# A change to a kernel

A Trainium2 kernel in raw Bass. Each change is traced through the code before it is run; then its result is given, and at the end why.

## The inputs

The reference program's inputs, by name, type and shape:

~~~text
x: float32 [2, 512, 128]
ctx_768: float32 [2, 154, 96]
L0_attn_w_attn: float32 [128, 384]
L0_attn_w_proj: float32 [128, 128]
L0_attn_lambda_q1: float32 [4]
L0_attn_lambda_q2: float32 [4]
L0_attn_lambda_k1: float32 [4]
L0_attn_lambda_k2: float32 [4]
L0_attn_gamma: float32 [8]
L0_xattn_Wq: float32 [128, 1024]
L0_xattn_Wk: float32 [96, 1024]
L0_xattn_Wv: float32 [96, 1024]
L0_xattn_Wo: float32 [1024, 128]
L0_xattn_bo: float32 [128]
L0_ffn_Wr: float32 [128, 8]
L0_ffn_br: float32 [8]
L0_ffn_Wi: float32 [8, 128, 512]
L0_ffn_bi: float32 [8, 512]
L0_ffn_Wg: float32 [8, 128, 512]
L0_ffn_bg: float32 [8, 512]
L0_ffn_Wo: float32 [8, 512, 128]
L0_ffn_bo: float32 [8, 128]
L0_ffn_gamma: float32 [8, 128]
L0_ffn_beta: float32 [8, 128]
~~~

## The kernel

This version passes the check below. Parts that the changes do not touch are left out, as marked.

~~~python
from contextlib import ExitStack
import numpy as np
import concourse.bass as bass
from concourse import mybir
F32 = mybir.dt.float32
F32R = mybir.dt.float32r
BF16 = mybir.dt.bfloat16
I32 = mybir.dt.int32
ALU = mybir.AluOpType
ACT = mybir.ActivationFunctionType
AX = mybir.AxisListType
P = 128
NB, TB, D = 2, 512, 128
T = NB * TB
QT, NT = TB // P, T // P
HD = 4
SH = D // HD
GH = 4
NG = SH // GH
STEPS = NB * NG
# ... lines 21 to 27 left out
XH, XD, KC, DE = 16, 64, 154, 96
XCOLS = XH * KC
XT = -(-XCOLS // P)
XPAD = XT * P
HPC = 3
XCH = -(-XH // HPC)
FOLD_RING = [6, 7, 5, 4]
# ... lines 35 to 44 stand in the diff
V_GROUPS = -(-XT // 3)
NE, F = 8, 512
FT = F // P
MAX_SLOTS = [(3, (0, 1)), (3, (2, 3)), (0, (0, 1, 2, 3)), (2, (0, 1)), (2, (2, 3)), (1, (0, 1, 2, 3))]
ROWS_SLOT = 2
SLOTS = len(MAX_SLOTS)
SLOT_AT = {0: 0, 1: 1, 3: 2, 4: 3, 6: 4, 8: 5}
PAIRS = 8
# ... lines 53 to 55 left out
SCORE_UNITS = []
for _h in (0, 2):
    SCORE_UNITS += [(0, (_h,)), (1, (_h,)), (0, (_h + 1,)), (1, (_h + 1,)), (2, (_h, _h + 1))]
UNITS = len(SCORE_UNITS)
DIAGONAL_DONE = [SCORE_UNITS.index((0, (_h,))) + 1 for _h in range(GH)]
# ... lines 61 to 70 stand in the diff
for _i in range(-2, STEPS - 2):
# ... lines 72 to 77 stand in the diff
for _k in range(XT):
    _banks = [h // HPO for h in segments(_k)]
    OUTPUT_RUNS.append([(_banks.index(c), _banks.count(c), c) for c in sorted(set(_banks))])
OUTPUT_LAST = [max(k for k in range(XT) if c in [h // HPO for h in segments(k)]) for c in range(XOB)]
def decoder_layer(nc, A, out):
    ctx = ExitStack()
    with ctx:
        def sb(name, shape, dt=F32):
            return ctx.enter_context(nc.sbuf_tensor(name, shape, dt))
        def sem(name):
            return ctx.enter_context(nc.semaphore(name))
# ... lines 89 to 97 left out
        ident = cut(columns, 0, P)
# ... lines 99 to 110 left out
        x_tok = sb("x_tok", [P, NT, D])
        scaled_proj = sb("scaled_proj", [P, D])
        lam = sb("lam", [P, 8])
        small = sb("small", [P, 6, NT * XH])
# ... lines 115 to 124 left out
        stacks = sb("stacks", [P, 4, 2, TB], BF16)
# ... lines 126 to 147 left out
        wqT = sb("wqT", [P, XH // 2, D])
        attn = wqT[:, :, :].rearrange("p a b -> p (a b)").rearrange("p (s i c) -> p s i c", s=STEPS, i=QT)
# ... lines 150 to 152 left out
        turned = [outputs[:, T + TB * b:T + TB * (b + 1)] for b in range(NB)]
        attn_rms = outputs[:, 0:T].rearrange("p (n c) -> p n c", n=NT)
# ... lines 155 to 160 left out
        x1 = sb("x1", [P, NT, D])
# ... lines 162 to 166 left out
        x1T = sb("x1T", [P, 2, T], F32R)
# ... lines 168 to 182 left out
        xneg_rows = sb("xneg_rows", [32, NB, TB], BF16)
        rec = small[:, 5, 0:2 * XH].rearrange("p (n h) -> p n h", n=2)
        duo = [ctx.enter_context(nc.psum_tensor(f"duo{n}", [P, 2, TB], F32)) for n in range(2)]
        bank = [duo[n // 2][:, n % 2, :] for n in range(4)]
        bank += [ctx.enter_context(nc.psum_tensor(f"bank{n}", [P, TB], F32))[:, :] for n in range(4, 8)]
        scratch = nc.dram_tensor("scratch", [NB * D * COMBOS, 2, TB], BF16, kind="Internal").ap()
        S = {n: sem(n) for n in (
# ... lines 190 to 192 left out
            "xproj_taken", "final_ready", "head_inv_done", "head_scaled", "head_done", "qk_ready", "v_ready",
            "v_copied", "high_ready", "parts_ready", "kt_ready", "kt_copied", "fold_ready", "fold_high",
            "fold_low", "max_ready", "slot_free", "neg_high", "neg_low", "rows_ready", "rows_copied",
            "st_ready", "exp_done", "masked", "v_staged", "pv_done", "ot_copied", "otr_done", "head_taken",
            "vb_ready", "vb_copied", "attn_ready", "attnT_ready", "attnT_copied", "proj_ready", "x1_ready",
            "x1T_ready", "x1T_high", "x1T_low", "dve_step", "lam_exp", "lam_in", "xmax_ready", "xmax_taken",
            "xneg_done", "xrows_ready", "xrows_copied", "xst_ready", "xexp_done", "xpv_ready", "xnorm_done",
            "xtr_ready", "xtr_copied", "xproj_ready", "x2_ready", "x2T_ready", "x2T_high", "x2T_low",
# ... lines 201 to 207 stand in the diff
        w_loaded = [sem(f"w_loaded{n}") for n in range(2)]
        block = ctx.enter_context(nc.Block())
        def has(n):
            return 0 <= n < STEPS
        BODIES = range(-2, STEPS + 2)
        def turned_pair(i):
            return (i - 3) // 2 if i >= 3 and i % 2 else None
        def turn_home(i):
# ... lines 216 to 221 stand in the diff
            sp.dma_start(xT[:, 0:TB], A["xT"][:, 0:TB]).then_inc(S["loaded_x"], 16)
            sp.dma_start(xT[:, TB:T], A["xT"][:, TB:T]).then_inc(S["loaded_x1"], 16)
            sp.dma_start(ctx_pad[0:DE, :, P:P + KC], A["ctxT"]).then_inc(S["loaded_cross"], 16)
            sp.dma_start(wk, A["wk"]).then_inc(S["loaded_cross"], 16)
            rows = scratch.rearrange("(b p c) o t -> b o p c t", b=NB, c=COMBOS)
            sp.wait_ge(S["consts_ready"], 2)
            def write(b, o, first, step, n, source, done):
                sp.dma_start(rows[b, o][:, first:first + step * (n - 1) + 1:step, :],
                             source.unsqueeze(1).broadcast_to([P, n, TB])).then_inc(done, 16)
            for b in range(NB):
                for o, source in enumerate((zeros_b, ones_b)):
                    write(b, o, SHIFT_ROW, 1, SHIFT_ROWS, source, S["written0"])
            sp.dma_start(wqT[:, :, :], A["wqT"].rearrange("(a p) d -> p a d", p=P)).then_inc(S["loaded_wq"], 16)
            def write_parts(b):
                sp.wait_ge(S["parts_ready"], 4 * (b + 1))
                for o, table in enumerate((Q_ROWS, K_ROWS)):
# ... lines 238 to 253 left out
            sp.wait_ge(S["written0"], writes + 16 * 2 * NB)
# ... lines 255 to 257 left out
            for i in BODIES:
# ... lines 259 to 264 left out
                if has(i + 3):
                    if i > 0:
                        sp.wait_ge(S["st_ready"], UNITS * i)
# ... lines 268 to 275 left out
            sp.wait_ge(S["st_ready"], UNITS * STEPS)
# ... lines 277 to 290 left out
            sp.wait_ge(S["v_staged"], STEPS)
# ... lines 292 to 294 left out
            sp.wait_ge(S["xpv_ready"], NT * XOB)
# ... lines 296 to 302 left out
        def _(act):
# ... lines 304 to 310 left out
            for b in range(NB):
                act.wait_ge(S["v_ready"], b + 1)
                nc.scalar.copy(v_all[:, b * NG:(b + 1) * NG, :, :].rearrange("p g j d -> p j g d"),
                               bank[4 + b].rearrange("p (j g d) -> p j g d", j=QT, g=NG)).then_inc(S["v_copied"], 1)
            act.dma_start(x_tok[:, :, :], A["x"].rearrange("(n p) d -> p n d", p=P)).then_inc(S["loaded_tok"], 16)
            act.dma_start(wo[:, :, :], A["wo"].rearrange("(k p) d -> p k d", p=P)).then_inc(S["loaded_tok"], 16)
            act.dma_start(gamma_beta[:, :], A["gamma_beta"]).then_inc(S["loaded_tok"], 16)
            for n in range(XH // 2):
# ... lines 319 to 321 left out
                for half in range(2):
                    own = slice(XD * half, XD * (half + 1))
                    nc.scalar.copy(kT[own, 2 * n + half, :], bank[FOLD_RING[n % 4]][own, 0:NB * KC]).then_inc(S["kt_copied"], 1)
            act.wait_ge(S["lam_in"], 1)
            nc.scalar.activation(lam[:, 2:4], lam[:, 0:2], ACT.Exp).then_inc(S["lam_exp"], 1)
            for n in range(NB * XCH):
                b, c = divmod(n, XCH)
                to, w = fold_heads(0, b, c)
                act.wait_ge(S["fold_ready"], n + 1)
                nc.scalar.activation(to, bank[FOLD_RING[n % 4]][:, 0:w * KC].rearrange("p (h s) -> p h s", h=w), ACT.Copy,
                                     scale=0.125).then_inc(S["fold_high"], 1)
            def copy_cross_v(n):
                b, g = divmod(n, V_GROUPS)
# ... lines 335 to 354 stand in the diff
                    act.wait_ge(S["otr_done"], pair - 1)
                nc.scalar.copy(out_t[pair % 2][:, :], bank[6]).then_inc(S["ot_copied"], 1)
            for i in BODIES:
                pair = turned_pair(i)
                if has(i):
                    if i >= 2:
                        act.wait_ge(S["pv_done"], i - 1)
                    if pair is not None:
                        take_out(pair)
                    for u, (part, heads) in enumerate(SCORE_UNITS):
                        act.wait_ge(S["st_ready"], UNITS * i + u + 1)
                        source = bank[EXP_RING[(UNITS * i + u) % 3]]
                        if part < 2:
                            to = pr[i % 2][:, heads[0], TB * part:TB * (part + 1)]
                        else:
                            to = pr[i % 2][:, heads[0]:heads[0] + 2, 2 * TB:HEAD_COLS]
                            source = source.rearrange("p (h t) -> p h t", h=2)
                        nc.scalar.activation(to, source, ACT.Exp).then_inc(S["exp_done"], 1)
                        beside(i, u)
# ... lines 374 to 390 stand in the diff
                    act.wait_ge(S["xpv_ready"], QT * XOB * b)
                for k in range(XT):
                    act.wait_ge(S["xst_ready"], XT * b + k + 1)
                    nc.scalar.activation(xprobs[:, k, :], bank[SCORE_RING[(XT * b + k) % 3]],
                                         ACT.Exp).then_inc(S["xexp_done"], 1)
                    if b == 0 and k == TURN_AT:
                        copy_turned(1)
                    if b == 0 and k == X1T_AT:
                        copy_x1T(1)
                    if b == 1 and k == X2T_AT:
                        copy_x2T(0)
                for t in range(QT):
                    n = QT * b + t
                    for half in range(2):
                        act.wait_ge(S["xtr_ready"], 2 * n + half + 1)
                        nc.scalar.copy(xattnT[:, n % 2, 4 * half:4 * half + 4, :],
# ... lines 407 to 409 left out
            act.wait_ge(S["xpv_ready"], NT * XOB)
# ... lines 411 to 428 left out
            for half in range(2):
                act.wait_ge(S["coefT_ready"], half + 1)
                nc.scalar.copy(coefT[half], bank[6 + half][0:2 * NE, :]).then_inc(S["coefT_copied"], 1)
            to = out.rearrange("(n p) d -> p n d", p=P)
            for half in range(2):
                own = slice(half * QT, (half + 1) * QT)
                act.wait_ge(S["final_ready"], half + 1)
                act.dma_start(to[:, own, :], weighted[:, own, :]).then_inc(S["stored"], 16)
        @block.gpsimd
        def _(pool):
# ... lines 439 to 442 left out
            for n, (region, value) in enumerate(pads):
                nc.gpsimd.memset(region, value).then_inc(S["pads_ready"], 1)
                pool.wait_ge(S["pads_ready"], n + 1)
            for n, (region, value) in enumerate(((ones_b, 1.0), (zeros_b, 0.0))):
# ... lines 447 to 450 left out
            pool.wait_ge(S["v_copied"], NB)
            for i in range(STEPS):
                if i >= 2:
                    pool.wait_ge(S["pv_done"], i - 1)
                at = 16 * (i % 2)
                nc.gpsimd.tensor_copy(v_now[:, i % 2, :, :, at:at + 8],
                                      v_all[:, i, :, :].rearrange("p j (h d) -> p j h d", h=2)).then_inc(S["v_staged"], 1)
                for h in range(GH):
                    pool.wait_ge(S["exp_done"], UNITS * i + DIAGONAL_DONE[h])
# ... lines 460 to 465 stand in the diff
                if e >= 2:
                    pool.wait_ge(S["up_ready"], 4 * FT * (e - 1))
                for m in range(2):
# ... lines 469 to 473 left out
            def residual(e, half):
                n = 2 * e + half
                if half == 0:
                    pool.wait_ge(S[f"rows_loaded{e % 2}"], 16 * (e // 2 + 1))
                    nc.gpsimd.tensor_tensor(rows_e[:, e % 2, 1, :], rows_e[:, e % 2, 1, :], rows_e[:, e % 2, 1, :],
                                            ALU.add).then_inc(S["rows2_ready"], 1)
                    pool.wait_ge(S["rows2_ready"], e + 1)
                if n >= 2:
                    pool.wait_ge(S["down_taken"], n - 1)
                nc.gpsimd.tensor_tensor(xres[:, half, :].rearrange("p (n d) -> p n d", n=QT),
                                        x2d[:, half * QT:(half + 1) * QT, :],
                                        rows_e[:, e % 2, 1:2, :].broadcast_to([P, QT, D]),
                                        ALU.add).then_inc(S["xres_ready"], 1)
            def accumulate(e):
                pool.wait_ge(S["weighted_ready"], e + 1)
                for half in range(2):
# ... lines 490 to 492 left out
                    nc.gpsimd.tensor_tensor(acc[:, own, :], x2[:, own, :] if e == 0 else acc[:, own, :],
                                            weighted[:, own, :], ALU.add).then_inc(S["acc_done"], 1)
            split(0)
            pool.wait_ge(S["xst_ready"], NB * XT)
            pool.wait_ge(S["xpv_ready"], NT * XOB)
# ... lines 498 to 510 left out
        def _(dve):
            count = [0]
            def link(ins):
                count[0] += 1
                ins.then_inc(S["dve_step"], 1)
                dve.wait_ge(S["dve_step"], count[0])
            def rsqrt(y, v, tmp):
                link(nc.vector.tensor_scalar(tmp.bitcast(I32), v.bitcast(I32), 1, None, ALU.logical_shift_right))
                link(nc.vector.tensor_scalar(y.bitcast(I32), tmp.bitcast(I32), -1.0, float(0x5F3759DF),
                                             ALU.mult, ALU.add))
                for _ in range(3):
                    link(nc.vector.tensor_tensor(tmp, y, y, ALU.mult))
                    link(nc.vector.scalar_tensor_tensor(out=tmp, in0=tmp, scalar=-0.5, in1=v, op0=ALU.mult, op1=ALU.mult))
                    link(nc.vector.scalar_tensor_tensor(out=y, in0=tmp, scalar=1.5, in1=y, op0=ALU.add, op1=ALU.mult))
            def statistics(src, tiles, mv, stats):
                for t in range(tiles):
                    ins = nc.vector.bn_stats(stats[:, t, :], src[:, t, :])
                    if t == tiles - 1:
                        link(ins)
                for t in range(tiles):
# ... lines 531 to 547 stand in the diff
                    own = slice(b * TB, (b + 1) * TB)
                    n = 2 * b + o
                    dve.wait_ge(S["high_ready"], n + 1)
                    link(nc.vector.scalar_tensor_tensor(out=rest[:, o, :], in0=bank[n], scalar=[0.25, 1.0][o],
                                                        in1=parts[:, o, 0, own], op0=ALU.mult, op1=ALU.subtract))
# ... lines 553 to 557 left out
            nc.vector.tensor_scalar(bgh[:, :, :], bg, 0.5, None, ALU.mult).then_inc(S["bgh_ready"], 1)
            lv = lambdas
            link(nc.vector.tensor_tensor(small[:, 0, 0:8].rearrange("p (a d) -> p a d", a=2), lv[:, :, 0, :],
                                         lv[:, :, 1, :], ALU.mult))
            nc.vector.tensor_reduce(lam[:, 0:2], small[:, 0, 0:8].rearrange("p (a d) -> p a d", a=2), AX.X,
                                    ALU.add).then_inc(S["lam_in"], 1)
            link(nc.vector.tensor_scalar(scaled_proj[:, :], w_proj, gamma_col, 1.0 - LAMBDA_INIT,
                                         ALU.mult, ALU.mult))
            dve.wait_ge(S["lam_exp"], 1)
            link(nc.vector.tensor_tensor(lam[:, 4:5], lam[:, 3:4], lam[:, 2:3], ALU.subtract))
            link(nc.vector.tensor_scalar(lam[:, 5:6], lam[:, 4:5], -LAMBDA_INIT, None, ALU.add))
# ... lines 569 to 579 left out
            def head_math(pair, home):
# ... lines 581 to 585 left out
                nc.vector.tensor_scalar(odd, odd, lam[:, 5:6], None, ALU.mult).then_inc(S["head_scaled"], 1)
                dve.wait_ge(S["head_scaled"], pair + 1)
                nc.vector.tensor_tensor(head_val[:, :, :], o[:, :, 0:8],
                                        head_inv[:, :].unsqueeze(2).broadcast_to([P, 2 * QT * GH, 8]),
                                        ALU.mult).then_inc(S["head_taken"], 1)
                val = head_val[:, :, :].rearrange("p (m two e) d -> p two e m d", two=2, e=2)
                dve.wait_ge(S["head_taken"], pair + 1)
                nc.vector.tensor_tensor(attn[:, 2 * pair:2 * pair + 2, :, :].rearrange("p s i (h d) -> p s (i h) d", h=2),
                                        val[:, 0], val[:, 1], ALU.add).then_inc(S["head_done"], 1)
# ... lines 595 to 599 left out
            def take_slot(i, n):
                s = i + 2
                home = duo[RING.index(("max", SLOTS * s + n)) % 2]
# ... lines 603 to 606 left out
                dve.wait_ge(S["max_ready"], SLOTS * s + n + 1)
# ... lines 608 to 613 left out
                nc.vector.tensor_reduce(neg_max[:, s % 2, heads[0]:heads[-1] + 1, qt], source, AX.X, ALU.max,
                                        negate=True).then_inc(S["slot_free"], 1)
            def body(i):
                pair = turned_pair(i)
                for u in range(UNITS):
                    if has(i + 2) and u in SLOT_AT:
                        take_slot(i, SLOT_AT[u])
                        if i == -2:
# ... lines 622 to 635 stand in the diff
                    s = i + 2
                    m = neg_max[:, s % 2, :, :]
                    dve.wait_ge(S["slot_free"], SLOTS * (s + 1))
                    nc.vector.tensor_copy(neg_maxb[:, s % 2, 0, :, :], m).then_inc(S["neg_high"], 1)
# ... lines 640 to 673 stand in the diff
                n, c = divmod(m, XCH)
                t = n % QT
                w = min(HPC, XH - HPC * c)
                ring = MAX_RING[n // QT]
                if m == QT * XCH:
                    dve.wait_ge(S["xrows_ready"], 1)
                dve.wait_ge(S["xmax_ready"], m + 1)
                nc.vector.tensor_reduce(xneg[:, t, HPC * c:HPC * c + w],
                                        bank[ring[m % QT_CHUNKS % len(ring)]][:, 0:w * KC].rearrange("p (h s) -> p h s", s=KC),
                                        AX.X, ALU.max, negate=True).then_inc(S["xmax_taken"], 1)
                if c == XCH - 1:
                    dve.wait_ge(S["xmax_taken"], m + 1)
                    link(nc.vector.tensor_copy(xnegb[:, t, 0, :], xneg[:, t, :]))
                    nc.vector.tensor_tensor(xnegb[:, t, 1, :], xneg[:, t, :], xnegb[:, t, 0, :],
# ... lines 688 to 697 stand in the diff
            link(ins)
            low_part(1)
            for b in range(NB):
                for t in range(QT):
# ... lines 702 to 704 left out
                    for k in range(XT):
                        if k in OUTPUT_LAST:
                            c = OUTPUT_LAST.index(k)
                            w = min(HPO, XH - HPO * c)
                            own = slice(HPO * c, HPO * c + w)
# ... lines 710 to 712 left out
                            nc.vector.tensor_tensor(xattn[:, n % 2, :].rearrange("p (h d) -> p h d", h=XH)[:, own, :],
                                                    o[:, :, 0:64],
                                                    rec[:, n % 2, own].unsqueeze(2).broadcast_to([P, w, 64]),
                                                    ALU.mult).then_inc(S["xnorm_done"], 1)
                        if b == 0 and k in VALUE_MAX:
                            take_maximum(QT_CHUNKS + XCH * t + VALUE_MAX.index(k))
                own = slice(b * QT, (b + 1) * QT)
                dve.wait_ge(S["xproj_ready"], QT * (b + 1))
                nc.vector.tensor_tensor(x2[:, own, :], bank[b].rearrange("p (n d) -> p n d", n=QT),
                                        x1[:, own, :], ALU.add).then_inc(S["xproj_taken"], 1)
                dve.wait_ge(S["xproj_taken"], b + 1)
                layer_norm(x2[:, own, :], x2[:, own, :], QT).then_inc(S["x2_ready"], 1)
# ... lines 725 to 755 left out
            stats = small[:, 0, 0:6 * NT].rearrange("p (n c) -> p n c", c=6)
            mv = small[:, 1, 0:2 * NT].rearrange("p (n c) -> p n c", c=2)
            v, y, tmp = small[:, 2, 0:NT], small[:, 3, 0:NT], small[:, 4, 0:NT]
            def gated(e, half, f):
# ... lines 760 to 763 left out
                nc.vector.scalar_tensor_tensor(out=hidden[half][:, f, :], in0=gate[:, f, :], scalar=1.0,
                                               in1=gelu[:, f, :], op0=ALU.add, op1=ALU.mult).then_inc(S["hidden_done"], 1)
            def take(e, half):
# ... lines 767 to 771 left out
                nc.vector.tensor_tensor(r[:, own, :], bank[4 + half].rearrange("p (n d) -> p n d", n=QT),
                                        xres[:, half, :].rearrange("p (n d) -> p n d", n=QT),
                                        ALU.add).then_inc(S["down_taken"], 1)
# ... lines 775 to 779 left out
            def apply(e, own, done):
                link(nc.vector.tensor_tensor(row[:, 0, own], y[:, own], coef[:, own, NE + e], ALU.mult))
                nc.vector.scalar_tensor_tensor(out=coef[:, own, e], in0=mv[:, own, 0], scalar=-1.0, in1=row[:, 0, own],
                                               op0=ALU.mult, op1=ALU.mult).then_inc(S["coef_ready"], 1)
# ... lines 784 to 795 left out
            dve.wait_ge(S["xtr_ready"], 2 * NT)
            nc.vector.tensor_scalar(x2d, x2, 2.0, None, ALU.mult).then_inc(S["applied"], 1)
# ... lines 798 to 825 left out
            for half, own in enumerate(halves):
# ... lines 827 to 829 left out
                layer_norm(weighted[:, own, :], weighted[:, own, :], QT).then_inc(S["final_ready"], 1)
        @block.tensor
        def _(pe):
# ... lines 833 to 846 left out
            for n in range(XH // 2):
                if n >= 4:
                    pe.wait_ge(S["kt_copied"], 2 * (n - 3))
                elif n == 2:
                    pe.wait_ge(S["v_copied"], NB)
                nc.tensor.matmul(bank[FOLD_RING[n % 4]][:, 0:NB * KC], wk[:, n * P:(n + 1) * P],
# ... lines 853 to 855 left out
            def fold_chunk(n):
# ... lines 857 to 859 left out
                for m, h in enumerate(range(XH)[FOLD_HEADS[c]]):
                    ins = nc.tensor.matmul(bank[FOLD_RING[n % 4]][:, m * KC:(m + 1) * KC],
                                           wqT[:, h // 2, :], kT[:, h, b * KC:(b + 1) * KC],
                                           start=True, stop=True)
                ins.then_inc(S["fold_ready"], 1)
            for n in range(NB * XCH - len(FOLD_AT)):
# ... lines 866 to 868 left out
            pe.wait_ge(S["parts_ready"], 8)
            pe.wait_ge(S["v_copied"], NB)
            pe.wait_ge(S["pads_ready"], 10)
# ... lines 872 to 878 stand in the diff
                qt, heads = MAX_SLOTS[n]
                home, w = duo[g % 2], (qt + 1) * P
                if n == 0:
                    pe.wait_ge(stack_loaded[b], 16 * (s // 4 + 1))
                    pe.wait_ge(alone_loaded[b], 16 * GH * (s // 4 + 1))
                two_before_taken(g)
                each = TB // w if qt < 2 else 1
                for m, h in enumerate(heads):
                    to, at = home[:, m // each, :], w * (m % each)
                    nc.tensor.matmul(to[:, at:at + w], stacks[:, b, 0, qt * P:(qt + 1) * P], k_alone[b][:, h, 0:w],
                                     start=(at == 0), stop=False, skip_group_check=True)
                for m in range(len(heads) // each):
                    to = home[:, m, 0:each * w].rearrange("p (h t) -> p h t", h=each)[:, :, qt * P:w]
                    ins = nc.tensor.matmul(to, identb[:, :], maskb[:, :].unsqueeze(1).broadcast_to([P, each, P]),
# ... lines 893 to 901 left out
            def score_unit(i, u):
# ... lines 903 to 905 left out
                if u == 0 and i == 0:
                    pe.wait_ge(S["fold_low"], NB * XCH)
                n = UNITS * i + u
                part, heads = SCORE_UNITS[u]
                if n >= 3:
                    pe.wait_ge(S["exp_done"], n - 2)
                to = bank[EXP_RING[n % 3]]
                for m, h in enumerate(heads):
                    for j, t, k, col in EXP_PARTS[part]:
                        at = col + m * TB // 2
# ... lines 916 to 919 left out
            def values(s, blocks):
                pe.wait_ge(S["masked"], GH * (s + 1))
                pe.wait_ge(S["exp_done"], UNITS * (s + 1))
                pe.wait_ge(S["v_staged"], s + 1)
                if s % 2 == 0 and s:
                    pe.wait_ge(S["ot_copied"], s // 2)
                for n in blocks:
                    j, t, k, col = VALUE_BLOCKS[n]
                    for h in range(GH):
                        ins = nc.tensor.matmul(bank[6][32 * h:32 * h + 32, t * P:(t + k) * P], v_now[:, s % 2, j, h // 2, :],
                                               pr[s % 2][:, h, col:col + k * P], start=(n == 0 and s % 2 == 0),
                                               stop=(n == len(VALUE_BLOCKS) - 1), skip_group_check=True)
                if n == len(VALUE_BLOCKS) - 1:
                    ins.then_inc(S["pv_done"], 1)
            def turn_pair(i, pair):
# ... lines 935 to 937 left out
                elif i < STEPS:
                    pe.wait_ge(S["rows_copied"], STEPS)
# ... lines 940 to 943 left out
            def body(i):
                pair = turned_pair(i)
                for u in range(UNITS):
                    if has(i + 2) and u in SLOT_AT:
                        max_slot(i, SLOT_AT[u])
                        if i == -2:
                            fold_chunk(FOLD_AT[SLOT_AT[u]])
                    if i == STEPS - 2 and SLOT_AT.get(u) == ROWS_SLOT:
                        pe.wait_ge(S["slot_free"], SLOTS * STEPS)
                        turn_rows(STEPS - 1, bank[3])
                    if has(i):
                        score_unit(i, u)
                    if pair is not None and u == TURN_TICK:
                        turn_pair(i, pair)
                    if has(i - 1) and u in VALUE_TICKS:
                        values(i - 1, VALUE_TICKS[u])
                    beside(i, u)
            def cross_value_group(n):
                b, g = divmod(n, V_GROUPS)
# ... lines 963 to 971 stand in the diff
                        at = max(P + k * P - KC * h, 0)
                        h = min(h, XH - 1)
                        ins = nc.tensor.matmul(to[:, 130 * m + 65 * s:130 * m + 65 * s + 65],
                                               ctx_pad[:, b, at:at + P],
                                               wv[:, h, :], start=True, stop=True)
                ins.then_inc(S["vb_ready"], 1)
            def turn_outputs(b):
# ... lines 979 to 997 stand in the diff
                w = min(HPC, XH - HPC * c) * KC
                ring = MAX_RING[n // QT]
                if m % QT_CHUNKS >= len(ring):
# ... lines 1001 to 1040 stand in the diff
                    pe.wait_ge(S["xrows_copied"], n // QT + 1)
                for half in range(2):
                    pe.wait_ge(S["xnorm_done"], XOB * (n + 1))
                    if n:
# ... lines 1045 to 1047 left out
                    for k in range(4):
                        ins = nc.tensor.transpose(bank[6 + half][:, k * P:(k + 1) * P],
                                                  xattn[:, n % 2, (4 * half + k) * P:(4 * half + k + 1) * P], ident)
                    ins.then_inc(S["xtr_ready"], 1)
            def cross_projection(n):
                pe.wait_ge(S["xtr_copied"], 2 * n + 2)
                to = bank[n // QT]
                for k in range(XH // 2):
                    ins = nc.tensor.matmul(to[:, (n % QT) * D:(n % QT + 1) * D], xattnT[:, n % 2, k, :], wo[:, k, :],
# ... lines 1057 to 1063 left out
            for b in range(NB):
                for k in range(XT):
                    m = XT * b + k
                    if k == 0:
                        pe.wait_ge(S["xrows_copied"], b + 1)
                        pe.wait_ge(S["x1T_low"], b + 1)
                        if b:
                            pe.wait_ge(S["xnorm_done"], QT * XOB * b)
                        else:
                            pe.wait_ge(S["exp_done"], UNITS * STEPS)
                    if m >= 3:
                        pe.wait_ge(S["xexp_done"], m - 2)
                    to = bank[SCORE_RING[m % 3]]
# ... lines 1077 to 1091 left out
                if b == 0:
                    pe.wait_ge(S["vb_copied"], NB * V_GROUPS)
                    pe.wait_ge(S["x1T_low"], NB)
                pe.wait_ge(S["xexp_done"], XT * (b + 1))
                for t in range(QT):
                    n = QT * b + t
                    started, done = [], OUTPUT_LAST
                    for k in range(XT):
                        for first, heads, c in OUTPUT_RUNS[k]:
                            if c not in started and n:
                                pe.wait_ge(S["xnorm_done"], XOB * (n - 1) + c + 1)
                            at = 65 * (segments(k)[first] % HPO)
# ... lines 1104 to 1120 left out
            def up(e, half):
# ... lines 1122 to 1124 left out
                for f in range(FT):
                    cols = slice(f * P, (f + 1) * P)
                    n = (2 * e + half) * FT + f
                    for m in range(2):
                        to = bank[2 * (f % 2) + m]
# ... lines 1130 to 1151 left out
            pe.wait_ge(S["xnorm_done"], NT * XOB)
            pe.wait_ge(S["x2T_low"], 1)
            for e in range(NE):
# ... lines 1155 to 1157 left out
                else:
                    turn_x2(1)
                    pe.wait_ge(S["x2T_copied"], NB)
                    pe.wait_ge(S["xnorm_done"], NT * XOB)
# ... lines 1162 to 1165 left out
                    pe.wait_ge(S["x2T_low"], NB)
# ... lines 1167 to 1218 left out
~~~

## The check

Each version is built for the chip and then run in the instruction-level simulator with its race detector on. The run must end, and the outputs must be finite and agree with the reference within bounds. A version can fail by a data race, a semaphore race, a deadlock, NaN or inf, wrong values, a read of memory that it has not written, or a refusal by the build. The simulator fills memory that was never written with NaN and refuses most reads of bytes that still belong to an earlier tile.

## Change 1, to the kernel above

~~~diff
--- before.py
+++ after.py
@@ -35,10 +35,11 @@
 FOLD_HEADS = [slice(HPC * c, min(HPC * (c + 1), XH)) for c in range(XCH)]
 HPO = 7
 XOB = -(-XH // HPO)
-MAX_RING, SCORE_RING = [[3, 4, 2], [1, 2]], [2, 3, 4]
-NORM_BANK = [2, 5]
+MAX_RING, SCORE_RING = [[1, 2], [1, 2]], [2, 3, 4]
+NORM_BANK = 5
+ROWS_BANK = [5, 7]
 VALUE_MAX = [3, 6, 9, 12, 15, 18]
-TURN_AT, PROJ_AT, X1T_AT = 4, 6, 15
+TURN_AT, PROJ_AT, X1T_AT = 9, 12, 19
 X2T_AT = 14
 XTR_AT, XPROJ_AT = 6, 13
 QT_CHUNKS = QT * XCH
@@ -61,10 +62,12 @@
 EXP_RING = [4, 5, 7]
 HEAD_COLS = 10 * P
 FOLD_AT = {n: NB * XCH - SLOTS + n for n in range(SLOTS)}
-V_AT = [{2: 0, 5: 1, 8: 2}, {5: 3, 7: 4, 9: 5}]
-MAX_TICK = 4
-MAX_EARLY = UNITS - MAX_TICK
-V_BESIDE_MAX = {MAX_EARLY + 1 + 2 * n: 6 + n for n in range(NB * V_GROUPS - 6)}
+ROOTS_BODY = 10
+NORM_AT = {(11, 7): 0, (12, 7): 1, (13, 9): 2}
+V_AT = {STEPS - 2: {3: 0, 5: 1, 7: 2, 9: 3}, STEPS - 1: {1: 4, 3: 5, 6: 6, 8: 7},
+        STEPS: {0: 8, 3: 9, 5: 10, 8: 11}, STEPS + 1: {1: 12, 2: 13}}
+CHUNK_TICKS = [(STEPS - 2, u) for u in range(3, UNITS)] + [(STEPS - 1, u) for u in range(UNITS)] + [(STEPS, u) for u in range(7)]
+CHUNK_AT = {at: m for m, at in enumerate(CHUNK_TICKS)}
 VALUE_BLOCKS = sorted((j, t, k, TB * part + col) for part, blocks in enumerate(EXP_PARTS) for j, t, k, col in blocks)
 TURN_SLOT = sum(1 for t in SLOT_AT if t < TURN_TICK)
 RING = []
@@ -72,6 +75,9 @@
     RING += [("max", SLOTS * (_i + 2) + n) for n in range(SLOTS)]
     if _i >= 3 and _i % 2:
         RING.insert(len(RING) - SLOTS + TURN_SLOT, ("turn", (_i - 3) // 2))
+    for (_b, _u), _n in NORM_AT.items():
+        if _b == _i:
+            RING.insert(len(RING) - sum(1 for t in SLOT_AT if t > _u), ("norm", _n))
 def segments(k):
     return [h for h in range(XH) if h * KC < (k + 1) * P and (h + 1) * KC > k * P]
 OUTPUT_RUNS = []
@@ -201,7 +207,7 @@
             "x2T_copied", "split_done", "up_ready", "gelu_done", "tanh_done", "hidden_done", "down_ready",
             "down_taken", "logits_ready", "gate_exp_in", "gate_exp", "xres_ready", "weighted_ready", "acc_done",
             "applied", "coef_ready", "coefT_ready", "coefT_copied", "corr_ready", "stored", "bgh_ready",
-            "rows2_ready")}
+            "rows2_ready", "squared", "roots_ready", "proj_added")}
         alone_loaded = [sem(f"alone_loaded{n}") for n in range(4)]
         stack_loaded = [sem(f"stack_loaded{n}") for n in range(4)]
         shift_loaded = [sem(f"shift_loaded{n}") for n in range(4)]
@@ -216,6 +222,16 @@
             if i < STEPS - 2:
                 return duo[RING.index(("turn", turned_pair(i))) % 2][:, 0, :]
             return bank[3] if i < STEPS else bank[7]
+        def attn_flat(b):
+            return wqT[:, :, :].rearrange("p a b -> p (a b)")[:, b * TB:(b + 1) * TB]
+        def scale_heads(engine, b, t):
+            roots = small[:, 3, 0:NG * QT * 2].rearrange("p (s i h) -> p s i h", s=NG, i=QT)
+            return engine.tensor_tensor(
+                attn_rms[:, b * QT + t, :].rearrange("p (g h d) -> p g h d", g=NG, h=2),
+                attn[:, b * NG:(b + 1) * NG, t, :].rearrange("p g (h d) -> p g h d", h=2),
+                roots[:, :, t, :].unsqueeze(3).broadcast_to([P, NG, 2, 8]), ALU.mult)
+        def norm_home(n, b):
+            return bank[NORM_BANK] if b else duo[RING.index(("norm", n)) % 2][:, 0, :]
         @block.sync
         def _(sp):
             sp.dma_start(w_attn, A["w_attn"]).then_inc(S["loaded_x"], 16)
@@ -335,20 +351,20 @@
                 w = min(3, XT - 3 * g)
                 act.wait_ge(S["vb_ready"], n + 1)
                 nc.scalar.copy(vblock[:, b, 3 * g:3 * g + w, :],
-                               bank[n % 2][:, 0:130 * w].rearrange("p (k c) -> p k c", k=w)).then_inc(S["vb_copied"], 1)
+                               bank[0][:, 0:130 * w].rearrange("p (k c) -> p k c", k=w)).then_inc(S["vb_copied"], 1)
             def copy_turned(b):
                 act.wait_ge(S["attnT_ready"], b + 1)
-                nc.scalar.copy(turned[b], bank[NORM_BANK[b]]).then_inc(S["attnT_copied"], 1)
+                nc.scalar.copy(turned[b], norm_home(0, b)).then_inc(S["attnT_copied"], 1)
             def copy_x1T(b):
                 act.wait_ge(S["x1T_ready"], b + 1)
-                nc.scalar.copy(x1T[:, 0, b * TB:(b + 1) * TB], bank[NORM_BANK[b]]).then_inc(S["x1T_high"], 1)
+                nc.scalar.copy(x1T[:, 0, b * TB:(b + 1) * TB], norm_home(2, b)).then_inc(S["x1T_high"], 1)
             def beside(i, u):
-                if i >= STEPS - 2:
-                    n = V_AT[i - STEPS + 2].get(u)
-                    if n is not None:
-                        copy_cross_v(n)
-                    if (i, u) == (STEPS - 1, 1):
-                        copy_turned(0)
+                if (i, u) == (11, 8):
+                    copy_turned(0)
+                if (i, u) == (14, 0):
+                    copy_x1T(0)
+                if i in V_AT and u in V_AT[i]:
+                    copy_cross_v(V_AT[i][u])
             def take_out(pair):
                 act.wait_ge(S["pv_done"], 2 * pair + 2)
                 if pair >= 2:
@@ -374,17 +390,15 @@
                 else:
                     if pair is not None:
                         take_out(pair)
-                    if i == STEPS:
-                        copy_x1T(0)
+                    for u in range(UNITS):
+                        beside(i, u)
             def copy_max_rows(b):
                 act.wait_ge(S["xrows_ready"], b + 1)
-                nc.scalar.copy(xneg_rows[:, b, :], bank[7][0:32, 0:TB // 2].bitcast(BF16)).then_inc(S["xrows_copied"], 1)
+                nc.scalar.copy(xneg_rows[:, b, :], bank[ROWS_BANK[b]][0:32, 0:TB // 2].bitcast(BF16)).then_inc(S["xrows_copied"], 1)
             def copy_x2T(b):
                 act.wait_ge(S["x2T_ready"], b + 1)
                 nc.scalar.copy(x2T[:, b * TB:(b + 1) * TB], bank[6 + b]).then_inc(S["x2T_copied"], 1)
                 nc.scalar.copy(x2Tr[:, 0, b * TB:(b + 1) * TB], bank[6 + b]).then_inc(S["x2T_high"], 1)
-            for n in V_BESIDE_MAX.values():
-                copy_cross_v(n)
             for b in range(NB):
                 copy_max_rows(b)
                 if b:
@@ -460,6 +474,14 @@
                     blocks = pr[i % 2][:, h, 0:TB].rearrange("p (j t) -> p j t", j=QT)
                     nc.gpsimd.affine_select(out=blocks, in_=blocks, compare_op=ALU.is_ge, fill=0.0, base=0,
                                             pattern=[[0, QT], [1, P]], channel_multiplier=-1).then_inc(S["masked"], 1)
+                if i == ROOTS_BODY - 1:
+                    pool.wait_ge(S["head_done"], NG // 2)
+                    nc.gpsimd.tensor_tensor(turned[0], attn_flat(0), attn_flat(0), ALU.mult).then_inc(S["squared"], 1)
+                if i == ROOTS_BODY:
+                    pool.wait_ge(S["roots_ready"], 1)
+                    for t in range(QT):
+                        ins = scale_heads(nc.gpsimd, 0, t)
+                    ins.then_inc(S["attn_ready"], 1)
             def split(e):
                 n = e % 2
                 pool.wait_ge(w_loaded[n], 16 * (e // 2 + 1))
@@ -531,17 +553,24 @@
                     ins = nc.vector.bn_aggr(mv[:, t, :], stats[:, t, :])
                     if t == tiles - 1:
                         link(ins)
-            def layer_norm(dst, src, tiles):
+            def norm_space(tiles):
+                mv = small[:, 1, 0:2 * tiles].rearrange("p (n c) -> p n c", c=2)
                 stats = small[:, 0, 0:6 * tiles].rearrange("p (n c) -> p n c", c=6)
-                mv = small[:, 1, 0:2 * tiles].rearrange("p (n c) -> p n c", c=2)
-                v, y, tmp = small[:, 2, 0:tiles], small[:, 3, 0:tiles], small[:, 4, 0:tiles]
-                statistics(src, tiles, mv, stats)
+                return (mv, stats) + tuple(small[:, n, 0:tiles] for n in (2, 3, 4))
+            def norm_roots(tiles):
+                mv, _, v, y, tmp = norm_space(tiles)
                 link(nc.vector.tensor_scalar(v, mv[:, :, 1], LN_EPS, None, ALU.add))
                 rsqrt(y, v, tmp)
+            def normalise(dst, src, tiles):
+                mv, _, _, y, _ = norm_space(tiles)
                 for t in range(tiles):
                     ins = nc.vector.tensor_scalar(dst[:, t, :], src[:, t, :], mv[:, t, 0:1], y[:, t:t + 1],
                                                   ALU.subtract, ALU.mult)
                 return ins
+            def layer_norm(dst, src, tiles):
+                statistics(src, tiles, *norm_space(tiles)[0:2])
+                norm_roots(tiles)
+                return normalise(dst, src, tiles)
             nc.vector.memset(kT, 0.0).then_inc(S["zeroed"], 1)
             for b in range(NB):
                 for o in range(2):
@@ -622,14 +651,20 @@
                             fold_low(FOLD_AT[SLOT_AT[u]])
                     if i == STEPS - 2 and SLOT_AT.get(u) == ROWS_SLOT:
                         copy_rows(STEPS - 1, bank[3])
-                    if (i, u) == (STEPS - 2, 3):
-                        head_rms(0)
-                    if (i, u) == (STEPS - 1, 3):
-                        first_norm(0)
-                    if (i, u) == (STEPS, 2):
+                    if (i, u) == (ROOTS_BODY, 5):
+                        head_roots(0)
+                    if (i, u) == (12, 9):
+                        first_add(0)
+                    if (i, u) == (13, 0):
+                        statistics(x1[:, 0:QT, :], QT, *norm_space(QT)[0:2])
+                    if (i, u) == (13, 3):
+                        norm_roots(QT)
+                    if (i, u) == (13, 6):
+                        normalise(x1[:, 0:QT, :], x1[:, 0:QT, :], QT).then_inc(S["x1_ready"], 1)
+                    if (i, u) == (14, 1):
                         low_part(0)
-                    if i == STEPS and u >= MAX_TICK:
-                        take_maximum(u - MAX_TICK)
+                    if (i, u) in CHUNK_AT:
+                        take_maximum(CHUNK_AT[i, u])
                     if pair is not None and u == TURN_TICK:
                         head_math(pair, turn_home(i))
                 if has(i + 2):
@@ -640,34 +675,34 @@
                     dve.wait_ge(S["neg_high"], s + 1)
                     nc.vector.tensor_tensor(neg_maxb[:, s % 2, 1, :, :], m, neg_maxb[:, s % 2, 0, :, :],
                                             ALU.subtract).then_inc(S["neg_low"], 1)
-            def head_rms(b):
-                dve.wait_ge(S["head_done"], NG // 2 * (b + 1))
+            def head_roots(b):
                 heads = NG * QT * 2
-                own = slice(b * NG, (b + 1) * NG)
                 ms, v, y, tmp = (small[:, n, 0:heads] for n in (1, 2, 3, 4))
-                flat = wqT[:, :, :].rearrange("p a b -> p (a b)")[:, b * TB:(b + 1) * TB]
-                link(nc.vector.tensor_tensor(turned[b], flat, flat, ALU.mult))
+                if b:
+                    dve.wait_ge(S["head_done"], NG // 2 * (b + 1))
+                    link(nc.vector.tensor_tensor(turned[b], attn_flat(b), attn_flat(b), ALU.mult))
+                else:
+                    dve.wait_ge(S["squared"], 1)
                 link(nc.vector.tensor_reduce(ms, turned[b].rearrange("p (n d) -> p n d", d=8), AX.X, ALU.add))
                 link(nc.vector.tensor_scalar(v, ms, 0.125, RMS_EPS, ALU.mult, ALU.add))
                 rsqrt(y, v, tmp)
-                roots = y.rearrange("p (s i h) -> p s i h", s=NG, i=QT)
-                for t in range(QT):
-                    ins = nc.vector.tensor_tensor(
-                        attn_rms[:, b * QT + t, :].rearrange("p (g h d) -> p g h d", g=NG, h=2),
-                        attn[:, own, t, :].rearrange("p g (h d) -> p g h d", h=2),
-                        roots[:, :, t, :].unsqueeze(3).broadcast_to([P, NG, 2, 8]), ALU.mult)
-                ins.then_inc(S["attn_ready"], 1)
-            def first_norm(b):
+                if b:
+                    for t in range(QT):
+                        ins = scale_heads(nc.vector, b, t)
+                    ins.then_inc(S["attn_ready"], 1)
+                else:
+                    nc.vector.tensor_copy(lam[:, 6:7], lam[:, 5:6]).then_inc(S["roots_ready"], 1)
+            def first_add(b):
                 own = slice(b * QT, (b + 1) * QT)
                 if b == 0:
                     dve.wait_ge(S["loaded_tok"], 48)
                 dve.wait_ge(S["proj_ready"], b + 1)
-                link(nc.vector.tensor_tensor(x1[:, own, :], bank[NORM_BANK[b]].rearrange("p (n d) -> p n d", n=QT),
-                                             x_tok[:, own, :], ALU.add))
-                layer_norm(x1[:, own, :], x1[:, own, :], QT).then_inc(S["x1_ready"], 1)
+                nc.vector.tensor_tensor(x1[:, own, :], norm_home(1, b).rearrange("p (n d) -> p n d", n=QT),
+                                        x_tok[:, own, :], ALU.add).then_inc(S["proj_added"], 1)
+                dve.wait_ge(S["proj_added"], b + 1)
             def low_part(b):
                 dve.wait_ge(S["x1T_high"], b + 1)
-                nc.vector.tensor_tensor(x1T[:, 1, b * TB:(b + 1) * TB], bank[NORM_BANK[b]],
+                nc.vector.tensor_tensor(x1T[:, 1, b * TB:(b + 1) * TB], norm_home(2, b),
                                         x1T[:, 0, b * TB:(b + 1) * TB].bitcast(F32),
                                         ALU.subtract).then_inc(S["x1T_low"], 1)
             def take_maximum(m):
@@ -688,10 +723,9 @@
                                             ALU.subtract).then_inc(S["xneg_done"], 1)
             for i in BODIES:
                 body(i)
-            for m in range(MAX_EARLY, QT_CHUNKS):
-                take_maximum(m)
-            head_rms(1)
-            first_norm(1)
+            head_roots(1)
+            first_add(1)
+            layer_norm(x1[:, QT:NT, :], x1[:, QT:NT, :], QT).then_inc(S["x1_ready"], 1)
             dve.wait_ge(S["x1T_ready"], NB)
             for t in range(NT):
                 ins = nc.vector.tensor_tensor(x1[:, t, :], x1[:, t, :], bo_bc, ALU.add)
@@ -872,7 +906,10 @@
             def two_before_taken(g):
                 if g >= 2:
                     kind, n = RING[g - 2]
-                    pe.wait_ge(S["slot_free"] if kind == "max" else S["head_taken"], n + 1)
+                    if kind == "norm":
+                        pe.wait_ge([S["attnT_copied"], S["proj_added"], S["x1T_low"]][n], 1)
+                    else:
+                        pe.wait_ge(S["slot_free"] if kind == "max" else S["head_taken"], n + 1)
             def max_slot(i, n):
                 s = i + 2
                 g, b = RING.index(("max", SLOTS * s + n)), s % 4
@@ -963,9 +1000,10 @@
                 if n == 0:
                     pe.wait_ge(S["loaded_wv"], 16)
                     pe.wait_ge(S["slot_free"], SLOTS * STEPS)
-                if n >= 2:
-                    pe.wait_ge(S["vb_copied"], n - 1)
-                to = bank[n % 2]
+                    pe.wait_ge(S["x1T_low"], 1)
+                else:
+                    pe.wait_ge(S["vb_copied"], n)
+                to = bank[0]
                 for m, k in enumerate(range(3 * g, min(3 * g + 3, XT))):
                     for s in range(2):
                         h = segments(k)[0] + s
@@ -979,19 +1017,25 @@
                 pe.wait_ge(S["attn_ready"], b + 1)
                 if b:
                     pe.wait_ge(S["exp_done"], UNITS * STEPS)
+                else:
+                    two_before_taken(RING.index(("norm", 0)))
                 for t in range(QT):
-                    ins = nc.tensor.transpose(bank[NORM_BANK[b]][:, t * P:(t + 1) * P], attn_rms[:, b * QT + t, :], ident)
+                    ins = nc.tensor.transpose(norm_home(0, b)[:, t * P:(t + 1) * P], attn_rms[:, b * QT + t, :], ident)
                 ins.then_inc(S["attnT_ready"], 1)
             def project(b):
                 pe.wait_ge(S["attnT_copied"], b + 1)
+                if b == 0:
+                    two_before_taken(RING.index(("norm", 1)))
                 for t in range(QT):
-                    ins = nc.tensor.matmul(bank[NORM_BANK[b]][:, t * D:(t + 1) * D], turned[b][:, t * P:(t + 1) * P],
+                    ins = nc.tensor.matmul(norm_home(1, b)[:, t * D:(t + 1) * D], turned[b][:, t * P:(t + 1) * P],
                                            scaled_proj[:, :], start=True, stop=True)
                 ins.then_inc(S["proj_ready"], 1)
             def turn_x1(b):
                 pe.wait_ge(S["x1_ready"], b + 1)
+                if b == 0:
+                    two_before_taken(RING.index(("norm", 2)))
                 for t in range(QT):
-                    ins = nc.tensor.transpose(bank[NORM_BANK[b]][:, t * P:(t + 1) * P], x1[:, b * QT + t, :], ident)
+                    ins = nc.tensor.transpose(norm_home(2, b)[:, t * P:(t + 1) * P], x1[:, b * QT + t, :], ident)
                 ins.then_inc(S["x1T_ready"], 1)
             def max_chunk(m):
                 n, c = divmod(m, XCH)
@@ -1001,40 +1045,35 @@
                     pe.wait_ge(S["xmax_taken"], m - len(ring) + 1)
                 elif m == QT_CHUNKS:
                     pe.wait_ge(S["xmax_taken"], m)
-                elif m == 0:
-                    pe.wait_ge(S["exp_done"], UNITS * STEPS)
+                else:
+                    pe.wait_ge(S["slot_free"], SLOTS * STEPS)
                     pe.wait_ge(S["x1T_low"], 1)
                 nc.tensor.matmul(bank[ring[m % QT_CHUNKS % len(ring)]][:, 0:w], x1T[:, 0, n * P:(n + 1) * P],
                                  fold[:, 0, n // QT, HPC * KC * c:HPC * KC * c + w],
                                  start=True, stop=True).then_inc(S["xmax_ready"], 1)
-            def beside(i, u):
-                if i == STEPS - 1 and u == 1:
-                    turn_outputs(0)
-                if i == STEPS - 1 and u == 3:
-                    project(0)
-                if i in (STEPS - 2, STEPS - 1) and u in V_AT[i - STEPS + 2]:
-                    cross_value_group(V_AT[i - STEPS + 2][u])
-                if i == STEPS and u == 1:
-                    turn_x1(0)
-                if i == STEPS and u >= MAX_TICK:
-                    max_chunk(u - MAX_TICK)
-            for i in BODIES:
-                body(i)
             def max_rows_of(b):
                 pe.wait_ge(S["xneg_done"], QT * (b + 1))
                 if b == 0:
-                    pe.wait_ge(S["head_taken"], PAIRS)
+                    pe.wait_ge(S["exp_done"], UNITS * STEPS)
                 else:
                     pe.wait_ge(S["xtr_copied"], 2 * QT)
                 for t in range(QT):
-                    ins = nc.tensor.transpose(bank[7][0:32, t * P // 2:(t + 1) * P // 2].bitcast(BF16),
+                    ins = nc.tensor.transpose(bank[ROWS_BANK[b]][0:32, t * P // 2:(t + 1) * P // 2].bitcast(BF16),
                                               xnegb[:, t, :, :].rearrange("p a h -> p (a h)"), identb[:, :])
                 ins.then_inc(S["xrows_ready"], 1)
-            for m in range(MAX_EARLY, QT_CHUNKS):
-                max_chunk(m)
-                if m in V_BESIDE_MAX:
-                    cross_value_group(V_BESIDE_MAX[m])
-            max_rows_of(0)
+            def beside(i, u):
+                if (i, u) in NORM_AT:
+                    (turn_outputs, project, turn_x1)[NORM_AT[i, u]](0)
+                if i in V_AT and u in V_AT[i]:
+                    cross_value_group(V_AT[i][u])
+                if (i, u) in CHUNK_AT:
+                    max_chunk(CHUNK_AT[i, u])
+                if (i, u) == (STEPS + 1, 0):
+                    max_rows_of(0)
+            for i in BODIES:
+                body(i)
+            for i in BODIES:
+                body(i)
             pe.wait_ge(S["ind_loaded"], 16)
             def cross_transposes(n):
                 if n % QT == 0:
~~~

### Trace

1. Hunks in order.
- Constants: `MAX_RING` becomes banks 1 and 2. `NORM_BANK` is 5 for b=1, and `ROWS_BANK` is new. The ACT ticks move. `NORM_AT`, `V_AT` and `CHUNK_AT` place work in bodies 10 to 17.
- `RING`: three "norm" entries are inserted.
- Semaphores: `squared`, `roots_ready` and `proj_added` are new.
- Helpers: `attn_flat`, `scale_heads`, `norm_home`.
- ACT: V copies now read only bank 0, `beside` gets new ticks and also runs in bodies without scores, and the trailing V loop goes.
- Pool: squares in step 9, head scaling in step 10.
- DVE: `layer_norm` is split, the first norm is spread over bodies 12 to 14, and chunk maxima follow `CHUNK_AT`.
- PE: `two_before_taken` handles norm entries. Value groups use bank 0 and wait `vb_copied` n. Chunks start on `slot_free` and `x1T_low`, `max_rows_of` uses `ROWS_BANK`, `beside` is rewritten, and the body loop moves to the end of the hunk.

2. Schedule counts. STEPS = 2*8 = 16, UNITS = 10, SLOTS = 6, XCH = 6, QT_CHUNKS = 24. `CHUNK_TICKS` gives 7 (body 14, u 3 to 9) + 10 (body 15) + 7 (body 16, u 0 to 6) = 24. XT = ceil(2464/128) = 20 and V_GROUPS = 7, so there are 14 groups. `V_AT` holds 4+4+4+2 = 14. Both totals match.

3. Is the ring consistent? Slot ticks are 0, 1, 3, 4, 6, 8. At (11,7) one slot tick lies beyond, so norm 0 enters before that body's last slot. At (12,7) it is the same, and at (13,9) none lies beyond, so norm 2 ends the ring. PE emits the slots at ticks up to 6, then the norm at 7, then the slot at 8, which is the ring order. The entry two later waits on `attnT_copied`, `proj_added` or `x1T_low` >= 1, each the last reader of its norm. On the first pass these homes are guarded.

4. Pool and DVE handshake. Pool in step 9 waits `head_done` >= 4, which pair 3 gives in DVE body 9. DVE (10,5) waits `squared`, and Pool step 10 waits `roots_ready`. The masks of step 10 are emitted before that wait, so `values(10)` in PE body 11 is not held by it. No cycle appears. Pool reads `small[:, 3]`, and the next printed DVE writer of that row is `norm_roots` at (13,3), after `proj_ready`, which follows `attn_ready`. Whether `head_math` uses those bytes is in left-out lines.

5. First chunks and value groups. `cross_value_group(0)` waits `slot_free` 96 and `x1T_low` 1 before it writes bank 0. DVE signals `x1T_low` at (14,1), after body 13, hence after all slots and the turn of pair 5. `max_chunk(0)` has the same two waits before bank 1. Chunk m from 2 to 23 waits `xmax_taken` >= m-1, so its bank's previous reader is done. Group n waits `vb_copied` >= n, which is the previous reader of bank 0. For the last one, group 13 at (17,2) waits `vb_copied` 13. These hold.

6. Row transposes. `max_rows_of(0)` at (17,0) waits `xneg_done` 4 and `exp_done` 160 before it writes bank 5. The score ring uses 4, 5, 7, so bank 5 is free by then. ACT reads it in `copy_max_rows(0)` after its bodies. The first pass holds here too.

7. The end of the PE hunk. The added lines are:
`for i in BODIES:` / `body(i)` / `for i in BODIES:` / `body(i)`.
The old hunk removed one such loop that stood before `max_rows_of`. The new text has two. No other engine repeats: DVE shows one `for i in BODIES: body(i)`, and ACT has one loop. So PE emits all twenty bodies, -2 to 17, and then all twenty again. Does anything stop the second pass?

8. Second pass, first trip. Body -2, u=0 calls `max_slot(-2, 0)`. s = 0, `g = RING.index(("max", 0))` = 0, home = duo[0], banks 0 and 1. The printed waits are `stack_loaded[0]` >= 16 and `alone_loaded[0]` >= 64, both reached long ago, and `two_before_taken(0)`, which waits for nothing since g < 2. The matmul with `start=(at == 0)` then writes bank 0.
The last PE write to bank 0 before it was `cross_value_group(13)` at (17,2), which increments `vb_ready` to 14. ACT answers with `nc.scalar.copy(vblock..., bank[0][:, 0:130 * w]...)` after `vb_ready` >= 14, and increments `vb_copied` to 14. PE has waited only for `vb_copied` >= 13 (in group 13). The wait for `NB * V_GROUPS` = 14 stands in the cross output section, after both loops. So the PE write and the ACT read of bank 0 have no order between them. The Trainium skill's PSUM page says the hardware does not arbitrate such a meeting on one bank and quadrant, and asks for semaphore guards by bank.

9. Does some other wait close it by accident? At body 17, ticks 3 to 9 have neither slots nor chunks; the prior-step values ticks have `has(16)` false. The turn of pair 7 in body 17 waits on an output counter, not on copy 13. Nothing printed intervenes.

10. Further trips. `fold_chunk(FOLD_AT[0])` is n = 6, `FOLD_RING[2]` = bank 5, while ACT may still be reading bank 5 in `copy_max_rows(0)`. Its hidden waits would have to cover that ACT copy to close this, and in the first pass the copy's counter, `xrows_copied`, is zero at this point, so such a wait would have stopped the kernel. This is a second unordered pair.
Later `score_unit(0, 0)` writes bank 4 on old `exp_done` counts, and the second `turn_outputs(0)` raises `attnT_ready` to 2, so ACT's `copy_turned(1)` reads bank 5 before the b=1 transposes exist.

11. Does a deadlock come first? The second pass repeats thresholds the counters already passed, since `wait_ge` on counters that only grow is met again. PE therefore does not stop, and its extra increments release others early rather than hold them. Wrong values would follow too, but later than the bank 0 overlap.

12. Weighing. The printed placements, rings and handoffs of the first pass hold. The doubled PE body loop is certain in the text, and its first matmul overwrites bank 0 against ACT's copy of value group 13 with no ordering wait. The forecast is a data race, reported ahead of the mistaken counts and wrong values that the same repetition would bring.

Verdict before the run: it fails with a data race (chance of passing: 3 in 100).

### Result

The version failed with a data race.

~~~text
RaceCondition: Single-core race (core 0)
READ(stacks) without proper synchronization with prior op WRITE(stacks) that updates ind_loaded to 16, but this READ only waited on ind_loaded >= 0. The prior op is SDMA packets on HWDGE queue of SP (qSPDynamicHW) engines 0,1,2,3,4,5,6,7,8,9,10,11,12,13,14,15 (#139 on engine 0).
Prior Instruction I-226 :  SP DMACopy wait:S[st_ready]>=160 out=[dt.bfloat16@stacks_set:[[4096, 32], [1, 2560]]] in=[dt.bfloat16@in_indicator_set:[[2560, 32], [1, 2560]]] queue=qSPDynamicHW mode=Copy oob_is_err=True cce_op=AluOpType.bypass single_packet=False ant_dge_precooked=True  update:S[ind_loaded]+=16
Current Instruction I-5333 :  PE Matmult wait:S[alone_loaded0]>=64 out=[dt.float32@duo0_set:[[1024, 128], [1, 512]]] in=[dt.bfloat16@x2_both_set:[[4096, 128], [1, 512]], dt.bfloat16@stacks_set+384:[[4096, 128], [1, 128]]] start_tensor_calc=True stop_tensor_calc=False tile_size=(128, 128) tile_position=(0, 0) 
~~~

## Trying a fix

Steps 7 and 8 found the doubled PE loop. I-5333 is its `max_slot(-2, 0)`: it waits `alone_loaded0` >= 64 and reads `stacks` at 384, which I-226 refills after `st_ready` >= 160. PE's `ind_loaded` wait stands after both loops, so one pass must go.

~~~diff
--- before.py
+++ after.py
@@ -1073,6 +1073,4 @@
             for i in BODIES:
                 body(i)
-            for i in BODIES:
-                body(i)
             pe.wait_ge(S["ind_loaded"], 16)
             def cross_transposes(n):
~~~

With one PE pass over `BODIES`, no slot reads `stacks` after SP's indicator load, and each PE counter rises as often as its readers expect. The remaining pass still runs after `beside` is defined. The risk is a fault that the repetition hid: left-out lines may let `head_math` touch `small[:, 3]` while Pool reads it, or overlap `turned[0]` with live data. The printed bank, ring and Pool handoffs hold, so a pass is likely. Chance of passing: 88 in 100.

The patched version passed the check.

The run confirms that one PE pass over `BODIES` passes the whole check; the patched version was not run on a chip. The patch cures the fault: the replayed reads are gone, and so are the repeated increments. It gives up no overlap and no part of the change. Moving the `ind_loaded` wait ahead of the second loop would not do, since the repeated counts would remain. The `head_math` risk rested on left-out lines, and the run reported no fault there.

## Why change 1 failed

A wait met earlier does not cover a buffer that a later DMA rewrites; the message and the code give this rule. The Trainium skill's DMA page adds that only the full 16 means all data has landed. Before the change, every max-slot read preceded PE's last score unit, whose count gates the DMA.

A chip would be harmed too (not run): nothing orders the read against the DMA, and the replay can overwrite live PSUM banks and repeats increments.

The trace in hindsight. The forecast was right. Step 7 decided it by finding the doubled loop, and step 8 reached the very matmul of the message. It followed only that matmul's write to bank 0; the reported pair is its read of `stacks`. Calling `stack_loaded` and `alone_loaded` "reached long ago" was true, but who had rewritten `stacks` since was not asked. The bank 0 overlap with copy 13 is likely real and not reported.

Step 10 claims too much in "reads bank 5 before the b=1 transposes exist": `copy_turned(1)` also follows `xst_ready` >= 10, and the cross-score loop stands after both body loops. Where PE issues the b=1 transposes is in left-out lines, so the printed code neither shows nor excludes that order. The step is also wrong that `score_unit(0, 0)` goes on old `exp_done` counts: its n is 0, and the printed wait on `exp_done` begins at n = 3.

Step 3 is false for norm 2: it ends the ring, so no entry two later waits on `x1T_low`. Norm 2 is ring entry 104, so its home is bank 0, which the wait on `x1T_low` in `cross_value_group(0)` guards instead; `max_chunk(0)` writes bank 1. Step 1 is loose too: `NORM_AT`, `V_AT` and `CHUNK_AT` start at body 11, and body 10 comes from `ROOTS_BODY`.

Step 9's waits for pair 7 and step 10's fold waits rested on left-out lines. The patched version has neither second-pass overlap.

To carry over. When a rewrite moves a driver loop past new definitions, count its occurrences on each engine. For a replayed instruction, check its operand reads as well as its output, since a wait met long ago does not cover a buffer reloaded since.
